# A change to a kernel

A Trainium2 kernel in raw Bass. Each change is traced through the code before it is run; then its result is given, and at the end why.

## The inputs

From the reference program:

~~~python
kernel_name = 'mk_adaln_d1_jaxref_r4_289a54'
~~~

The reference program's inputs, by name, type and shape:

~~~text
L0_attn_hidden_states: float32 [2, 2048, 512]
L0_attn_q_w: float32 [512, 512]
L0_attn_q_b: float32 [512]
L0_attn_k_w: float32 [512, 512]
L0_attn_k_b: float32 [512]
L0_attn_v_w: float32 [512, 512]
L0_attn_v_b: float32 [512]
L0_attn_o_w: float32 [512, 512]
L0_attn_o_b: float32 [512]
L0_ffn_lut: float32 [16]
L0_ffn_gate_idx: int32 [1376, 512]
L0_ffn_up_idx: int32 [1376, 512]
L0_ffn_down_idx: int32 [512, 1376]
L0_c: float32 [2, 512]
L0_wmod: float32 [512, 3072]
~~~

## The kernel

This version passes the check below. Parts that the changes do not touch are left out, as marked.

~~~python
from contextlib import ExitStack
import concourse.bass as bass
from concourse import mybir
ALU = mybir.AluOpType
ACT = mybir.ActivationFunctionType
AX = mybir.AxisListType
F32 = mybir.dt.float32
F16 = mybir.dt.float16
U32 = mybir.dt.uint32
I32 = mybir.dt.int32
RMAX = bass.bass_isa.ReduceOp.max
P = 128
BATCHES, SEQ, HID = 2, 2048, 512
HEADS = 16
HEAD = HID // HEADS
INTER = 1376
TABLE = 16
KC = HID // P
GROUP = 512
TILES = GROUP // P
GROUPS = BATCHES * SEQ // GROUP
PER_BATCH = SEQ // GROUP
FC = -(-INTER // P)
TAIL = INTER - (FC - 1) * P
OUTS = 2 * TILES + KC
LN_EPS = 1e-5
ATTN_EPS = 1e-6
# ... lines 28 to 35 stand in the diff
    ("pick", "r", "m1", "b", 5), ("pick", "c", "m1", "d", 7), ("leaf", "b", 4, None, 8), ("leaf", "d", 5, None, 9),
    ("pick", "r", "m2", "c", 9), ("pick", "b", "m1", "d", 11), ("leaf", "c", 6, None, 12), ("leaf", "d", 7, None, 13),
    ("bit", "m0", 8, None, 15), ("pick", "c", "m1", "d", 15), ("pick", "b", "m2", "c", 17),
    ("pick", "r", "m0", "b", 18), ("store", None, "r", None, 19),
]
LOOK_BUFS = ("r", "b", "c", "d", "m0", "m1", "m2")
STEPS = len(LOOK_STEPS)
C_MAX, C_AMAX, C_POW, C_INV = 0, 8, 16, 24
S_K, S_V, S_Q, S_H1, S_H2, S_LUT, S_M0, S_M1 = range(8)
C_SPLIT, C_INV_K, C_INV_V, C_INV_Q, C_NEG_Q, C_INV_G, C_HID, C_INV_D, C_INV_O, C_TMP = 32, 33, 34, 35, 36, 37, 38, 39, 40, 42
def adaln_kernel(nc, x, qwT, qb, kwT, kb, vwT, vb, owT, ob, lut, gateT, upT, downT, cT, wmod, out):
    with ExitStack() as ctx:
# ... lines 48 to 68 left out
        w_ffn = sb("w_ffn", [P, PIECES * GROUP], U32)
# ... lines 70 to 73 left out
        xn2 = part(arena, 2 * tile_w, F32, TILES, HID)
        ffn = w_ffn[:, :].bitcast(F16).rearrange("p (j w k n h) -> p j w k n h", j=FC, w=PARTS, k=KC, h=2)
        ffn_idx = w_ffn[:, :].bitcast(I32).rearrange("p (j w k n) -> p j w k n", j=FC, w=PARTS, k=KC)
# ... lines 77 to 85 left out
        hid_f = sb("hid_f", [P, 2, GROUP], F32)
        att_T = [hid_f[:, 0].rearrange("p (k n) -> p k n", k=KC), part(look_flat, tile_w, F32, KC, P)]
        m_tmp = [hid_f[:, 1], part(look_flat, tile_w + HID, F32, 1, HID)[:, 0]]
        xg = sb("xg", [P, 2, TILES, HID], F32)
        h = sb("h", [P, 2, 2, KC, GROUP], F16)
        q0 = h[:, 0].rearrange("p a b c -> p (a b c)").bitcast(F32).rearrange("p (k n) -> p k n", k=KC)
# ... lines 92 to 112 left out
        ga_row = sb("ga_row", [P, BATCHES, HID], F32)
        gb_row = sb("gb_row", [P, BATCHES, HID], F32)
# ... lines 115 to 129 left out
        stats = sb("stats", [P, TILES, 6], F32)
        mv = sb("mv", [P, TILES, 2], F32)
        ve = sb("ve", [P, TILES], F32)
        rstd = sb("rstd", [P, TILES], F32)
        nmr = sb("nmr", [P, TILES], F32)
        half = sb("half", [P, TILES], F32)
# ... lines 136 to 144 left out
        consts, silu_done, rep_done, cols_done, rows_done, rows_read = sems(
            "consts silu_done rep_done cols_done rows_done rows_read")
        maxed, reduced, dve_step, pool_step, h1_ready, q_ready, obga_ready, w_split = sems(
            "maxed reduced dve_step pool_step h1_ready q_ready obga_ready w_split")
        att_done, attT_done, attT_read, m_done, m_read, m_ready = sems(
            "att_done attT_done attT_read m_done m_read m_ready")
        x_in = [sem("x_in0"), sem("x_in1")]
        stats_raw, stats_done, ve_done, rstd_done, nmr_done, xn_done = sems(
            "stats_raw stats_done ve_done rstd_done nmr_done xn_done")
        xT_done, h_f_done, h_done, proj_done = sems("xT_done h_f_done h_done proj_done")
        k_read, k_neg, k_pos, k_act, kp_done, v_read = sems("k_read k_neg k_pos k_act kp_done v_read")
        q_neg, q_read, q_act, qp_done, qp_out = sems("q_neg q_read q_act qp_done qp_out")
        kv_done, kv_read = sems("kv_done kv_read")
        look, looked = sems("look looked")
        waited = sem("waited")
        q0_in, q_in, qs_done, z_done, z_read, rec_done, qn_f_done, qn_hi_done, qn_done = sems(
            "q0_in q_in qs_done z_done z_read rec_done qn_f_done qn_hi_done qn_done")
# ... lines 162 to 169 left out
        xv = x.rearrange("b (g t p) d -> (b g) p t d", t=TILES, p=P)
        ov = out.rearrange("b (g t p) d -> (b g) p t d", t=TILES, p=P)
        def chunked(w, k=KC):
            return w.rearrange("(k p) n -> p k n", k=k)
        def flat(v):
            return v.rearrange("p k n -> p (k n)")
        def c1(i):
            return sc[:, bass.ds(i, 1)]
        def rows_of(j):
            return P if j < FC - 1 else TAIL
        def last_use(j):
            return j - 1 if j >= 2 else -j
        def wait_apart(eng, s, n):
            eng.wait_ge(s, n)
            eng.sem_inc(waited, 1)
# ... lines 185 to 190 stand in the diff
                eng.sem_inc(s, n)
        @block.sync
        def _(sp):
            primed(sp, ((qp_out, 16),))
            sp.dma_start(ct, chunked(cT)).then_inc(c_in, 16)
            sp.dma_start(lut_f, lut.partition_broadcast(P)).then_inc(lut_in, 16)
            def load_mod(m):
                sp.dma_start(mod_raw[m], chunked(wmod[:, m * HID:(m + 1) * HID])).then_inc(mod_in[m], 16)
            load_mod(1)
            load_mod(0)
            sp.dma_start(xg[:, 0], xv[0]).then_inc(x_in[0], 16)
# ... lines 202 to 204 left out
            for row, src in ((kb_row[:], kb), (vb_row[:], vb), (obga[:, 0], ob), (obga[:, 1], ob)):
                sp.dma_start(row, src.partition_broadcast(P)).then_inc(rows_in, 16)
# ... lines 207 to 225 left out
            for j in range(4, FC):
                if j == FC - 1:
                    sp.wait_ge(consts, 2)
                load_indices(j, idx_rest)
            def stage_a(g, par, load):
                if load:
                    sp.wait_ge(xT_done, 4 * g + 4)
                    sp.dma_start(xg[:, par], xv[g + 2]).then_inc(x_in[par], 16)
                sp.wait_ge(qp_done, 4 * g + 8)
                sp.dma_start(qp_dram[g], flat(qp[:])).then_inc(qp_out, 16)
            stage_a(0, 0, True)
            with sp.Fori(0, 2) as pair:
                for par in (1, 0):
                    stage_a(2 * pair + (2 - par), par, True)
            stage_a(5, 1, True)
# ... lines 241 to 244 left out
            stage_a(6, 0, False)
            sp.wait_ge(proj_done, OUTS * 7 + 2 * OUTS)
            sp.wait_ge(qp_out, 16 * 7 + 16)
            sp.dma_start(flat(q0), qp_dram[0]).then_inc(q0_in, 16)
            stage_a(7, 1, False)
# ... lines 250 to 274 left out
        def _(pool):
            primed(pool, ((h_done, 4), (kp_done, 4), (qp_done, 4), (nmr_done, 2), (qn_done, 4), (h2_done, 4),
                          (nmr2_done, 2), (hid_done, FC), (y_done, 4)))
# ... lines 278 to 291 left out
            def all_max(n, count):
                pool.wait_ge(maxed, count)
                pool.partition_all_reduce(c1(C_AMAX + n), c1(C_MAX + n), P, RMAX).then_inc(reduced, 1)
                pool.wait_ge(reduced, count)
# ... lines 296 to 305 left out
            def xn_a(n, par):
                norm(n, stats_done, ve_done, rstd_done, nmr_done)
                for t in range(TILES):
                    pool.tensor_scalar(xg[:, par, t], xg[:, par, t], rstd[:, t:t + 1], nmr[:, t:t + 1],
                                       ALU.mult, ALU.add).then_inc(xn_done, 1)
            def h_lo_a(n, par, c):
                pool.wait_ge(h_f_done, 4 * n + c + 5)
                pool.tensor_tensor(h[:, par, 1, c], h_f[:, c % 2], h[:, par, 0, c], ALU.subtract).then_inc(h_done, 1)
            def kp_out(g, t):
                pool.wait_ge(k_act, 4 * g + t + 1)
                pool.tensor_tensor(kp[:, t % 2], k_e, kp[:, t % 2], ALU.add).then_inc(kp_done, 1)
# ... lines 317 to 332 stand in the diff
                pool.wait_ge(qn_hi_done, k)
                pool.tensor_tensor(qn[:, 1, c], qn_f[:, c % 2], qn[:, 0, c], ALU.subtract).then_inc(qn_done, 1)
            def xob(n, par):
                wait_apart(pool, x_in[par], 64 + 16 * (n // 2 + 1))
                wait_apart(pool, obga_ready, n // PER_BATCH + 1)
                for t in range(TILES):
                    pool.tensor_tensor(xg[:, par, t], xg[:, par, t], obga[:, n // PER_BATCH], ALU.add).then_inc(xob_done, 1)
            def xn_b(n, par, rows):
                norm(n, stats2_done, ve2_done, rstd2_done, nmr2_done)
                wait_apart(pool, x2T_done, 4 * n + 4)
                for t in range(TILES):
# ... lines 344 to 349 left out
            norm(0, stats_done, ve_done, rstd_done, nmr_done)
            all_max(S_K, 2)
            all_max(S_H1, 3)
            all_max(S_V, 4)
            for c in range(KC):
                h_lo_a(0, 0, c)
            pool.wait_ge(h_done, 8)
            all_max(S_Q, 5)
            def h2_max():
                pool.wait_ge(xn_done, 4 * 1 + 4)
                all_max(S_H2, 6)
# ... lines 361 to 379 stand in the diff
            def hid_lo(g, j):
                m, i = rows_of(j), j % 2
                pool.wait_ge(hid_hi_done, FC * g + j + 1)
                pool.tensor_tensor(hid[0:m, i, 1], hid_f[0:m, i], hid[0:m, i, 0], ALU.subtract).then_inc(hid_done, 1)
            def stage_b(g, par, more, extra={}):
                n, np = g + 1, 1 - par
                before = {1: [lambda: qn_lo(n, 0)], 2: [lambda: qn_lo(n, 1)], 3: [lambda: qn_lo(n, 2), lambda: xob(n, np)],
                          4: [lambda: qn_lo(n, 3)], 9: [lambda: h_lo_b(n, np, 1)], 10: [lambda: h_lo_b(n, np, 3)]}
                after = {6: [lambda: xn_b(n, np, xn2)], 8: [lambda: h_lo_b(n, np, 0)], 9: [lambda: h_lo_b(n, np, 2)]}
                for j in range(FC):
                    if more:
                        run(before, j)
                    hid_lo(g, j)
                    if more:
                        run(after, j)
                    run(extra, j)
                for t in range(TILES):
# ... lines 397 to 409 left out
        def _(act):
            primed(act, ((h_f_done, 4), (k_pos, 4), (q_read, 4), (z_read, 4), (h2_f_done, 4),
# ... lines 412 to 417 left out
            def h_a(n, par, c):
                b = n // PER_BATCH
                act.wait_ge(xT_done, 4 * n + c + 1)
                act.wait_ge(h_done, 4 * n + c + 3)
                if c == 0:
                    act.wait_ge(proj_done, OUTS * n + OUTS)
                h_chunk(par, c, h_f_done, modm[:, 0, c, bass.ds(b, 1)], modm[:, 1, c, bass.ds(b, 1)])
            def v_out(g, t):
                act.wait_ge(proj_done, OUTS * g + 2 * t + 2 + 2 * OUTS)
# ... lines 427 to 430 left out
            def k_acts(g, t):
                act.wait_ge(k_read, 4 * g + t + 1)
                act.wait_ge(kp_done, 4 * g + t + 4)
                act.wait_ge(kv_done, 4 * g + t + 3)
                act.activation(k_e, k_t, ACT.Relu, scale=-1.0).then_inc(k_neg, 1)
                act.activation(kp[:, t % 2], k_t, ACT.Relu).then_inc(k_pos, 1)
                act.wait_ge(k_neg, 4 * g + t + 1)
                act.activation(k_e, k_e, ACT.Exp, scale=-1.0).then_inc(k_act, 1)
            def q_acts(g, c):
                act.wait_ge(proj_done, OUTS * g + 2 * TILES + c + 1 + 2 * OUTS)
                act.wait_ge(qp_done, 4 * g + c + 4)
                if c == 0:
                    act.wait_ge(qp_out, 16 * g + 16)
                src = bank[2 + c]
                act.activation(q_e, src[:], ACT.Relu, bias=qb_neg[:, c:c + 1], scale=c1(C_NEG_Q)).then_inc(q_neg, 1)
# ... lines 446 to 460 stand in the diff
                act.wait_ge(z_done, k)
                act.wait_ge(qn_done, k + 2)
                act.activation(qn_f[:, c % 2], bank[c % 2][:], ACT.Copy, bias=ATTN_EPS / SEQ).then_inc(z_read, 1)
            def qn_hi(n, c):
                act.wait_ge(qn_f_done, 4 * n + c + 1)
                if c == 0:
                    act.wait_ge(o_done, 4 * n + 4)
                act.activation(qn[:, 0, c], qn_f[:, c % 2], ACT.Copy).then_inc(qn_hi_done, 1)
            def h_b(n, par, c):
                b = n // PER_BATCH
                act.wait_ge(x2T_done, 4 * n + c + 5)
                act.wait_ge(h2_done, 4 * n + c + 3)
                if c == 0:
                    act.wait_ge(up_done, FC * n + FC)
                h_chunk(par, c, h2_f_done, modm[:, 2, c, bass.ds(b, 1)], modm[:, 3, c, bass.ds(b, 1)])
            def row_out(i):
                act.wait_ge(rows_done, i + 1)
                act.activation((ga_row, gb_row)[i // 2][:, i % 2], bank[ROW_BANK[i]][:], ACT.Copy).then_inc(rows_read, 1)
            act.wait_ge(nmr_done, 4)
            for t in range(TILES):
                act.activation(xg[:, 0, t], xg[:, 0, t], ACT.Identity, bias=nmr[:, t:t + 1],
                               scale=rstd[:, t:t + 1]).then_inc(xn_done, 1)
            act.wait_ge(h1_ready, 1)
            for c in range(KC):
                h_a(0, 0, c)
            row_out(0)
            row_out(1)
            act.wait_ge(q_ready, 1)
            stage_a(0, 0, True, {2: [lambda: row_out(2)], 3: [lambda: row_out(3)]})
            with act.Fori(0, 2) as pair:
# ... lines 491 to 501 stand in the diff
                m = rows_of(j)
                act.wait_ge(gate_done, FC * g + j + 1)
                act.wait_ge(hid_f_done, FC * g + FC + last_use(j))
                act.activation(silu_g[0:m, j % 2], bank[6][0:m], ACT.Silu, scale=c1(C_INV_G)[0:m]).then_inc(silu_g_done, 1)
            def hid_hi(g, j):
                m, i = rows_of(j), j % 2
                act.wait_ge(hid_f_done, FC * g + j + 1 + FC)
                act.wait_ge(down_done, FC * g + FC + last_use(j))
                act.activation(hid[0:m, i, 0], hid_f[0:m, i], ACT.Copy).then_inc(hid_hi_done, 1)
            def stage_b(g, par, more):
                n, np = g + 1, 1 - par
                before = {0: [lambda: den(n, 0)], 1: [lambda: qn_hi(n, 0), lambda: den(n, 1)],
                          2: [lambda: qn_hi(n, 1), lambda: den(n, 2)], 3: [lambda: qn_hi(n, 2), lambda: den(n, 3)],
                          4: [lambda: qn_hi(n, 3)], 8: [lambda: h_b(n, np, 0)], 9: [lambda: h_b(n, np, 2)]}
                after = {8: [lambda: h_b(n, np, 1)], 9: [lambda: h_b(n, np, 3)]}
                for j in range(FC):
                    silu_gate(g, j)
                    if more:
                        run(before, j)
                    hid_hi(g, j)
                    if more:
# ... lines 523 to 531 left out
        def _(dve):
            primed(dve, ((kv_read, 2), (look, STEPS), (hid_f_done, FC), (y_read, 4)))
# ... lines 534 to 544 left out
            def absmax(src, n):
                axis = {1: AX.X, 2: AX.XY, 3: AX.XYZ}[len(src.shape) - 1]
                dve.tensor_reduce(c1(C_MAX + n), src, axis, ALU.max, apply_absolute_value=True).then_inc(maxed, 1)
            def weight(i, n, count, col):
                dve.wait_ge(reduced, count)
# ... lines 550 to 568 left out
            def stats_a(n, par):
                dve.wait_ge(x_in[par], 16 * (n // 2 + 1))
                dve.wait_ge(nmr_done, 2 * n + 2)
                for t in range(TILES):
                    dve.bn_stats(stats[:, t], xg[:, par, t]).then_inc(stats_raw, 1)
                for t in range(TILES):
# ... lines 575 to 585 left out
            dve.wait_ge(reduced, 1)
# ... lines 587 to 599 left out
            dve.wait_ge(reduced, 3)
            mod_scale(0, S_H1)
            inverse(C_INV_K, S_K)
            dve.sem_inc(h1_ready, 1)
# ... lines 604 to 612 left out
            dve.sem_inc(q_ready, 1)
            def h2_columns():
                dve.wait_ge(cols_done, 2)
                mod_columns(2, S_H2)
            def h2_scales():
                dve.wait_ge(reduced, 6)
# ... lines 619 to 625 left out
            def clamp(row):
                sign, size = hid_f[:, 0].bitcast(U32), hid_f[:, 1].bitcast(U32)
                link(dve.tensor_scalar(sign.bitcast(F32), row, 0.0, None, ALU.is_ge))
                link(dve.tensor_scalar(size, row.bitcast(U32), MAGNITUDE, None, ALU.bitwise_and))
                link(dve.tensor_scalar(sign.bitcast(F32), sign.bitcast(F32), 2.0, -1.0, ALU.mult, ALU.add))
                link(dve.scalar_tensor_tensor(row, size.bitcast(F32), 0.25, sign.bitcast(F32), ALU.max, ALU.mult))
            def look_step(p, wide, i, done):
# ... lines 633 to 637 left out
                if done + need:
                    dve.wait_ge(look, done + need)
# ... lines 640 to 651 left out
                ins.then_inc(look, 1)
            def in_twos(first, pieces):
                return [(first + p, p + 1 < pieces) for p in range(0, pieces, 2)]
            def lookup(units, before, share, shares):
                total = len(units) * STEPS
                if share == 0:
                    dve.wait_ge(look, before)
                    dve.sem_clear(look)
                for i in range(total * share // shares, total * (share + 1) // shares):
                    p, wide = units[i // STEPS]
                    look_step(p, wide, i % STEPS, i // STEPS * STEPS)
            def k_out(g, t):
                dve.wait_ge(proj_done, OUTS * g + 2 * t + 1 + 2 * OUTS)
                dve.wait_ge(k_pos, 4 * g + t + 4)
                dve.scalar_tensor_tensor(k_t, bank[2 + 2 * t % 4][:], c1(C_INV_K), kb_row[:],
                                         ALU.mult, ALU.add).then_inc(k_read, 1)
            def kv_sum(g):
                dve.wait_ge(kv_done, 4 * g + 8)
                for i in range(2):
                    acc = kv[:, g // PER_BATCH, 2 * i:2 * i + 2]
                    dve.wait_ge(kv_read, 2 * g + i + 1)
                    dve.tensor_tensor(acc, acc, kv_bank[i], ALU.add).then_inc(kv_read, 1)
            def stage_a(g, par, more, look=None, extra={}):
                if more:
                    stats_a(g + 1, 1 - par)
                for o in range(OUTS):
                    run(extra, (o, 0))
                    if o < 2 * TILES and o % 2 == 0:
                        k_out(g, o // 2)
                    run(extra, o)
                    if o == OUTS - 1:
                        kv_sum(g)
                    if look:
                        units, before, share, shares = look
                        lookup(units, before, share + o, shares)
            def m_att(b):
                link(dve.tensor_scalar(ksq[:, b], kv[:, b, :, P], 1.0 / SEQ, None, ALU.mult))
                link(dve.tensor_scalar(krec[:], kv[:, b, :, P], 1e-30, None, ALU.max))
                link(dve.reciprocal(krec[:], krec[:]))
                for c in range(KC):
                    a = kv[:, b, c, 0:P]
                    link(dve.scalar_tensor_tensor(a, a, krec[:, c:c + 1], vb_row[:, c * P:(c + 1) * P], ALU.mult, ALU.add))
                    link(dve.tensor_tensor(a, a, same_head[:], ALU.mult))
                dve.sem_inc(att_done, 1)
            def m_attT(b):
                dve.wait_ge(attT_done, b + 1)
                dve.tensor_copy(att_T[b], bank[0][:].rearrange("p (k n) -> p k n", k=KC)).then_inc(attT_read, 1)
            def m_out(b, c):
                dve.wait_ge(m_done, b * KC + c + 1)
                dve.tensor_tensor(m_full[:, b * KC + c], bank[(c + 1) % 2][:], ga_row[:, b], ALU.mult).then_inc(m_read, 1)
            def m_max(b):
                dve.wait_ge(m_read, b * KC + KC)
                absmax(m_full[:, b * KC:b * KC + KC], S_M0 + b)
            def m_scale(b):
                dve.wait_ge(reduced, 7 + b)
                pow2(S_M0 + b)
                link(dve.tensor_scalar(c1(C_SPLIT), c1(C_INV + S_M0 + b), 2.0 ** 13, None, ALU.mult))
                link(dve.tensor_scalar(c1(C_INV_O + b), c1(C_POW + S_M0 + b), 2.0 ** -29, None, ALU.mult))
            def m_cut(b, c):
                c = b * KC + c
                link(dve.tensor_scalar(m_tmp[b], m_full[:, c], c1(C_SPLIT), None, ALU.mult))
                link(dve.tensor_copy(m_split[:, c, 0], m_tmp[b]))
                link(dve.tensor_tensor(m_split[:, c, 1], m_tmp[b], m_split[:, c, 0], ALU.subtract))
            def o_bias(b):
                link(dve.tensor_tensor(obga[:, b], obga[:, b], ga_row[:, b], ALU.mult))
                dve.sem_inc(obga_ready, 1)
            def qs_all(n, q, s, count):
                dve.wait_ge(s, count)
                for c in range(KC):
                    dve.tensor_scalar(q[:, c], q[:, c], ksq[:, n // PER_BATCH, c:c + 1], None, ALU.mult).then_inc(qs_done, 1)
            def qn_full(n, q, c):
                k = 4 * n + c + 1
                dve.wait_ge(z_read, k + 4)
                dve.reciprocal(qn_f[:, c % 2], qn_f[:, c % 2]).then_inc(rec_done, 1)
                dve.wait_ge(rec_done, k)
                dve.scalar_tensor_tensor(qn_f[:, c % 2], q[:, c], 2.0 ** 15, qn_f[:, c % 2],
                                         ALU.mult, ALU.mult).then_inc(qn_f_done, 1)
            def x1_tile(n, par, t):
                k = 4 * n + t + 1
                dve.wait_ge(o_done, k + 4)
                dve.wait_ge(xob_done, k)
                dve.scalar_tensor_tensor(xg[:, par, t], bank[t % 2][:], c1(C_INV_O + n // PER_BATCH), xg[:, par, t],
                                         ALU.mult, ALU.add).then_inc(x1_done, 1)
                dve.wait_ge(x1_done, k)
                if t == 0:
                    dve.wait_ge(nmr2_done, 2 * n + 2)
                dve.bn_stats(stats[:, t], xg[:, par, t]).then_inc(stats2_raw, 1)
                wait_apart(dve, stats2_raw, k)
# ... lines 740 to 772 stand in the diff
                dve.wait_ge(silu_g_done, k + 1)
                dve.wait_ge(up_done, k + 2 * FC)
                dve.wait_ge(hid_done, FC * g + FC + last_use(j))
                dve.scalar_tensor_tensor(hid_f[0:m, i], bank[7][0:m], c1(C_HID)[0:m], silu_g[0:m, i],
                                         ALU.mult, ALU.mult).then_inc(hid_f_done, 1)
            def y_tile(g, t):
                k = 4 * g + t + 1
                dve.wait_ge(y_done, k + 2)
                dve.scalar_tensor_tensor(y_t[:, t % 2], bank[2 + t][:], c1(C_INV_D), gb_row[:, g // PER_BATCH],
                                         ALU.mult, ALU.mult).then_inc(y_read, 1)
            def stage_b(g, par, more, load, looks=False, extra={}, early={}):
                n, np = g + 1, 1 - par
                before = {5: [lambda: x1_tile(n, np, 1)], 6: [lambda: x1_tile(n, np, 3)]}
                after = {0: [lambda: qn_full(n, qp, 0)], 1: [lambda: qn_full(n, qp, 1)], 2: [lambda: qn_full(n, qp, 2)],
                         3: [lambda: qn_full(n, qp, 3)], 4: [lambda: x1_tile(n, np, 0)], 5: [lambda: x1_tile(n, np, 2)]}
                for j in range(FC):
                    if more:
                        run(before, j)
                    run(early, j)
                    hid_full(g, j)
                    if more:
                        run(after, j)
                    run(extra, j)
# ... lines 796 to 802 stand in the diff
                        if j == FC - 2:
                            dve.wait_ge(look, LOOK_B0 * STEPS)
                            dve.sem_inc(looked, 1)
                dve.wait_ge(down_done, FC * g + 2 * FC)
                for t in range(TILES):
                    y_tile(g, t)
            qs_all(1, qp, q_in, 16)
            stage_b(0, 0, True, True, True)
            stage_b(1, 1, True, True, extra={
                2: [lambda: m_att(1)], 6: [lambda: m_attT(1)], 7: [lambda: m_out(1, 2), lambda: m_out(1, 3), lambda: m_max(1)],
                8: [lambda: m_scale(1)], 9: [lambda: m_cut(1, 0), lambda: m_cut(1, 1)],
                10: [lambda: m_cut(1, 2), lambda: m_cut(1, 3), lambda: dve.sem_inc(m_ready, 1)]},
                early={7: [lambda: m_out(1, 0), lambda: m_out(1, 1)]})
# ... lines 816 to 821 left out
        def _(pe):
            primed(pe, ((proj_done, 2 * OUTS), (kv_done, 4), (o_done, 4), (x2T_done, 4), (up_done, 2 * FC), (down_done, FC)))
            def three(dst, pairs, start=True, stop=True):
                last = None
                for i, ((a_hi, a_lo), (b_hi, b_lo)) in enumerate(pairs):
                    first, end = start and i == 0, stop and i == len(pairs) - 1
                    pe.matmul(dst, a_hi, b_hi, start=first, stop=False)
# ... lines 829 to 831 left out
            def turn(src, c, done):
                for t in range(TILES):
                    last = pe.transpose(bank[c % 2][:, t * P:(t + 1) * P], src[:, t, c * P:(c + 1) * P], ident[:])
                last.then_inc(done, 1)
            def xT_a(n, par, c):
                if c == 0:
                    pe.wait_ge(xn_done, 4 * n + 4)
                pe.wait_ge(h_f_done, 4 * n + c + 3)
                turn(xg[:, par], c, xT_done)
            def out_a(g, par, o):
                if o == 0:
                    pe.wait_ge(h_done, 4 * g + 8)
# ... lines 844 to 850 left out
                if o < 2 * TILES:
# ... lines 852 to 854 left out
                else:
                    c = o - 2 * TILES
                    pairs = [((whi[:, 2, k, c * P:(c + 1) * P], wlo[:, 2, k, c * P:(c + 1) * P]), (hi, lo))
                             for k, (hi, lo) in enumerate(h_chunks)]
                three(bank[2 + o % 4][:], pairs).then_inc(proj_done, 1)
            def kv_a(g, t):
                pe.wait_ge(kp_done, 4 * g + t + 5)
                pe.wait_ge(v_read, 4 * g + t + 1)
                if t == 0:
                    pe.wait_ge(kv_read, 2 * g + 2)
                for c in range(KC):
                    n = P + 1
                    at = (c % 2) * n
# ... lines 868 to 891 stand in the diff
                    last = pe.transpose(bank[0][:, c * P:(c + 1) * P], kv[:, b, c, 0:P], ident[:])
                last.then_inc(attT_done, 1)
            def m_prod(b, c):
                if c == 0:
                    pe.wait_ge(ow_in[b], 16)
                    pe.wait_ge(attT_read, b + 1)
                    if b == 0:
                        pe.wait_ge(h_f_done, 4 * 6 + 4 + 4)
                    else:
                        pe.wait_ge(x1_done, 4 * 2 + 4)
                elif c > 1:
                    pe.wait_ge(m_read, b * KC + c - 1)
                pe.matmul(bank[(c + 1) % 2][:], att_T[b][:, c], owt[b][:, c], start=True, stop=True).then_inc(m_done, 1)
            def z_piece(n, q, c):
                pe.wait_ge(qs_done, 4 * n + c + 1)
                if c < 2:
                    pe.wait_ge(h2_f_done, 4 * n + c + 3)
                else:
                    pe.wait_ge(z_read, 4 * n + c + 3)
                pe.matmul(bank[c % 2][:], same_head[:], q[:, c], start=True, stop=True).then_inc(z_done, 1)
            def o_piece(n, t):
                b = n // PER_BATCH
                if t == 0:
                    pe.wait_ge(m_ready, b + 1)
                    pe.wait_ge(qn_done, 4 * n + 8)
                if t < 2:
                    pe.wait_ge(z_read, 4 * n + 3 + t + 4)
                else:
                    pe.wait_ge(x1_done, 4 * n + t - 1)
                pairs = [((qn[:, 0, c, t * P:(t + 1) * P], qn[:, 1, c, t * P:(t + 1) * P]),
                          (m_split[:, b * KC + c, 0], m_split[:, b * KC + c, 1])) for c in range(KC)]
                three(bank[t % 2][:], pairs).then_inc(o_done, 1)
# ... lines 924 to 940 left out
            def row(i, s):
# ... lines 942 to 950 left out
            xT_a(0, 0, 0)
            xT_a(0, 0, 1)
            pe.wait_ge(rep_done, BATCHES * KC)
            row(0, 2)
            row(1, 2)
            xT_a(0, 0, 2)
            xT_a(0, 0, 3)
            pe.wait_ge(rows_read, 2)
            def row_b(b):
                pe.wait_ge(h_f_done, 4 + 3 + b)
                row(2 + b, 5)
            def columns_b():
# ... lines 963 to 980 stand in the diff
                m = rows_of(j)
                pairs = [((ffn[:, j, w, k, 0:m, 0], ffn[:, j, w, k, 0:m, 1]), (h[:, par, 0, k], h[:, par, 1, k]))
                         for k in range(KC)]
                return three(dst[0:m], pairs)
            def gate(g, par, j):
                if j == 0:
                    pe.wait_ge(h2_done, 4 * g + 8)
                pe.wait_ge(silu_g_done, FC * g + j + 1)
                gate_up(g, par, j, 0, bank[6]).then_inc(gate_done, 1)
            def up(g, par, j):
                pe.wait_ge(hid_f_done, FC * g + FC + j)
                gate_up(g, par, j, 1, bank[7]).then_inc(up_done, 1)
            def down(g, j):
                m, i = rows_of(j), j % 2
                pe.wait_ge(hid_done, FC * g + j + 1 + FC)
# ... lines 996 to 998 left out
                for t in range(TILES):
                    pairs = [((hid[0:m, i, 0, t * P:(t + 1) * P], hid[0:m, i, 1, t * P:(t + 1) * P]),
                              (w_down[0:m, :, 0], w_down[0:m, :, 1]))]
                    last = three(bank[2 + t][:], pairs, start=(j == 0), stop=(j == FC - 1))
                last.then_inc(down_done, 1)
            def stage_b(g, par, more, before={}, after={}, looks=False):
                n, np = g + 1, 1 - par
                b_attn = {0: [lambda: z_piece(n, qp, 0)], 1: [lambda: z_piece(n, qp, 1)], 2: [lambda: z_piece(n, qp, 2)],
                          3: [lambda: z_piece(n, qp, 3)], 5: [lambda: o_piece(n, 1)], 6: [lambda: o_piece(n, 3)],
                          8: [lambda: t_piece(n, xn2, 0)], 9: [lambda: t_piece(n, xn2, 2)]}
                a_attn = {4: [lambda: o_piece(n, 0)], 5: [lambda: o_piece(n, 2)], 8: [lambda: t_piece(n, xn2, 1)],
                          9: [lambda: t_piece(n, xn2, 3)]}
                for j in range(FC):
                    if looks and j >= FC - 2:
                        pe.wait_ge(looked, j - (FC - 2) + 3)
# ... lines 1014 to 1016 left out
                    if more:
# ... lines 1018 to 1021 left out
                    if more:
                        run(a_attn, j)
                    run(after, j)
                if more:
                    gate(g + 1, np, 0)
                down(g, FC - 1)
# ... lines 1028 to 1032 left out
            stage_b(1, 1, True,
                    {7: [lambda: m_prod(1, 0), lambda: m_prod(1, 1)], 8: [lambda: pe.wait_ge(m_read, 2 * KC)]},
                    {6: [lambda: m_turn(1)], 7: [lambda: m_prod(1, 2), lambda: m_prod(1, 3)]})
# ... lines 1036 to 1067 left out
~~~

## The check

Each version is built for the chip and then run in the instruction-level simulator with its race detector on. The run must end, and the outputs must be finite and agree with the reference within bounds. A version can fail by a data race, a semaphore race, a deadlock, NaN or inf, wrong values, a read of memory that it has not written, or a refusal by the build. The simulator fills memory that was never written with NaN and refuses most reads of bytes that still belong to an earlier tile. The race detector takes semaphore waits and drains, with what follows from them, as order. Queue order serves between TensorE's matmuls and transposes, except in the row-tile case below; on another engine it does not order a compute instruction's write after an earlier compute instruction's read, whatever the distance. It also counts as data races, when nothing orders them, two engines on one PSUM bank and 32-partition quadrant, reads included; two matmuls from different row tiles of one tiling mode into one bank and quadrant; and two Pool instructions in which different Q7 cores both read or both write the same 16 partitions, the cores being counted from each operand's start partition. A wait on an engine's compute instruction covers its earlier compute instructions. Most reads of SBUF or PSUM bytes last written under another tensor's name are refused, padding included.

## Change 1, to the kernel above

~~~diff
--- before.py
+++ after.py
@@ -28,8 +28,9 @@
 EXPONENT, MAGNITUDE = 0x7F800000, 0x7FFFFFFF
 PARTS = 3
 PIECES = FC * PARTS
-LOOK_0, LOOK_PAIR, LOOK_5, LOOK_6 = 6, 7, 4, 3
-LOOK_B0 = PIECES - LOOK_0 - 2 * LOOK_PAIR - LOOK_5 - LOOK_6
+LOOK_0, LOOK_PAIR, LOOK_5, LOOK_6, LOOK_7 = 5, 7, 4, 2, 2
+LOOK_A = LOOK_0 + 2 * LOOK_PAIR + LOOK_5 + LOOK_6 + LOOK_7
+LOOK_B0 = PIECES - LOOK_A
 LOOK_STEPS = [
     ("bit", "m1", 2, None, 0), ("bit", "m2", 4, None, 0), ("ones", "m0", None, None, 0),
     ("leaf", "b", 1, None, 3), ("leaf", "r", 0, None, 3), ("leaf", "c", 2, None, 3), ("leaf", "d", 3, None, 3),
@@ -185,6 +186,7 @@
         def run(extra, at):
             for piece in extra.get(at, ()):
                 piece()
+        XN_SLOT, XT_SLOT, M_LATE = 3, 5, 1
         ROW_BANK, COL_BANK = (2, 3, 0, 1), (7, 0)
         def primed(eng, pairs):
             for s, n in pairs:
@@ -317,16 +319,16 @@
             def qp_sum(g, c):
                 pool.wait_ge(q_act, 4 * g + c + 1)
                 pool.tensor_tensor(qp[:, c], q_e, qp[:, c], ALU.add).then_inc(qp_done, 1)
-            def stage_a(g, par, more, extra={}):
+            def stage_a(g, par, more, extra={}, late=0):
                 for o in range(OUTS):
                     if o < 2 * TILES and o % 2 == 1:
                         kp_out(g, o // 2)
-                    if more and o == 4:
+                    if more and o == XN_SLOT:
                         xn_a(g + 1, 1 - par)
                     if o >= 2 * TILES:
                         qp_sum(g, o - 2 * TILES)
-                    if more and 7 <= o < 11:
-                        h_lo_a(g + 1, 1 - par, o - 7)
+                    if more and 0 <= o - late - XT_SLOT - 1 < KC:
+                        h_lo_a(g + 1, 1 - par, o - late - XT_SLOT - 1)
                     run(extra, o)
             def qn_lo(n, c):
                 k = 4 * n + c + 1
@@ -361,19 +363,18 @@
             def clear_tail():
                 pool.wait_ge(cols_done, 2)
                 pool.memset(w_ffn[:, (FC - 1) * PARTS * GROUP:PIECES * GROUP], 0).then_inc(consts, 1)
-            stage_a(0, 0, True, {5: [h2_max, clear_tail]})
+            stage_a(0, 0, True, {4: [h2_max, clear_tail]})
             with pool.Fori(0, 2) as pair:
                 for par in (1, 0):
                     stage_a(2 * pair + (2 - par), par, True)
             stage_a(5, 1, True)
             def m0_max():
-                pool.wait_ge(h_done, 4 * 7 + 8)
-                pool.wait_ge(qp_done, 4 * 6 + 8)
+                pool.wait_ge(xn_done, 4 * 7 + 4)
+                pool.wait_ge(kp_done, 4 * 6 + 3 + 4)
                 all_max(S_M0, 7)
-            stage_a(6, 0, True, {11: [m0_max]})
-            stage_a(7, 1, False, {2: [lambda: xob(0, 0)], 6: [lambda: qn_lo(0, 0)], 8: [lambda: qn_lo(0, 1)],
-                                  10: [lambda: qn_lo(0, 2)]})
-            qn_lo(0, 3)
+            stage_a(6, 0, True, {6: [m0_max]}, M_LATE)
+            stage_a(7, 1, False, {2: [lambda: xob(0, 0)], 5: [lambda: qn_lo(0, 0)], 7: [lambda: qn_lo(0, 1)],
+                                  9: [lambda: qn_lo(0, 2)], 10: [lambda: qn_lo(0, 3)]})
             xn_b(0, 0, xg[:, 1])
             for c in range(KC):
                 h_lo_b(0, 0, c)
@@ -446,15 +447,15 @@
                 act.activation(qp[:, c], src[:], ACT.Relu, bias=qb_col[:, c:c + 1], scale=c1(C_INV_Q)).then_inc(q_read, 1)
                 act.wait_ge(q_neg, 4 * g + c + 1)
                 act.activation(q_e, q_e, ACT.Exp, scale=-1.0).then_inc(q_act, 1)
-            def stage_a(g, par, more, extra={}):
+            def stage_a(g, par, more, extra={}, late=0):
                 for o in range(OUTS):
                     if o < 2 * TILES and o % 2 == 1:
                         k_acts(g, o // 2)
                         v_out(g, o // 2)
                     if o >= 2 * TILES:
                         q_acts(g, o - 2 * TILES)
-                    if more and 6 <= o < 10:
-                        h_a(g + 1, 1 - par, o - 6)
+                    if more and 0 <= o - late - XT_SLOT < KC:
+                        h_a(g + 1, 1 - par, o - late - XT_SLOT)
                     run(extra, o)
             def den(n, c):
                 k = 4 * n + c + 1
@@ -491,11 +492,10 @@
                 for par in (1, 0):
                     stage_a(2 * pair + (2 - par), par, True)
             stage_a(5, 1, True)
-            stage_a(6, 0, True)
-            stage_a(7, 1, False, {4: [lambda: den(0, 0)], 5: [lambda: den(0, 1)], 6: [lambda: qn_hi(0, 0)],
-                                  7: [lambda: den(0, 2)], 8: [lambda: qn_hi(0, 1)], 9: [lambda: den(0, 3)],
-                                  10: [lambda: qn_hi(0, 2)]})
-            qn_hi(0, 3)
+            stage_a(6, 0, True, late=M_LATE)
+            stage_a(7, 1, False, {3: [lambda: den(0, 0)], 4: [lambda: den(0, 1)], 5: [lambda: qn_hi(0, 0), lambda: den(0, 2)],
+                                  7: [lambda: qn_hi(0, 1), lambda: den(0, 3)], 9: [lambda: qn_hi(0, 2)],
+                                  10: [lambda: qn_hi(0, 3)]})
             for c in range(KC):
                 h_b(0, 0, c)
             def silu_gate(g, j):
@@ -740,33 +740,36 @@
                 dve.bn_aggr(mv[:, t], stats[:, t]).then_inc(stats2_done, 1)
             dve.wait_ge(idx_first, 6 * 16)
             pair_steps = -(-LOOK_PAIR // 2) * STEPS
-            stage_a(0, 0, True, (in_twos(0, LOOK_0), STEPS, 0, OUTS), {4: [h2_columns], 5: [h2_scales]})
-            dve.wait_ge(look, LOOK_0 // 2 * STEPS)
-            dve.sem_inc(look, pair_steps - LOOK_0 // 2 * STEPS)
+            stage_a(0, 0, True, (in_twos(0, LOOK_0), STEPS, 0, OUTS), {3: [h2_columns], 5: [h2_scales]})
+            steps_0 = -(-LOOK_0 // 2) * STEPS
+            dve.wait_ge(look, steps_0)
+            dve.sem_inc(look, pair_steps - steps_0)
             dve.wait_ge(idx_rest, (FC - 2) * 3 * 16)
             with dve.Fori(0, 2) as pair:
                 units = in_twos(LOOK_PAIR * pair + LOOK_0, LOOK_PAIR)
                 for par in (1, 0):
                     stage_a(2 * pair + (2 - par), par, True, (units, pair_steps, (1 - par) * OUTS, 2 * OUTS))
-            stage_a(5, 1, True, (in_twos(LOOK_0 + 2 * LOOK_PAIR, LOOK_5), pair_steps, 0, OUTS))
+            stage_a(5, 1, True, (in_twos(LOOK_0 + 2 * LOOK_PAIR, LOOK_5), pair_steps, 0, OUTS),
+                    {1: [lambda: m_att(0)], 4: [lambda: m_attT(0)]})
             dve.wait_ge(look, LOOK_5 // 2 * STEPS)
             dve.sem_inc(looked, 1)
             dve.wait_ge(rows_read, 4)
-            stage_a(6, 0, True, ([(LOOK_0 + 2 * LOOK_PAIR + LOOK_5 + p, False) for p in range(LOOK_6)],
-                                 LOOK_5 // 2 * STEPS, 0, OUTS),
-                    {(0, 0): [lambda: m_att(0)], 1: [lambda: clamp(ga_row[:, 0])], 2: [lambda: m_attT(0)],
-                     4: [lambda: m_out(0, 0)], 5: [lambda: m_out(0, 1)],
-                     6: [lambda: m_out(0, 2)], 7: [lambda: m_out(0, 3)], 8: [lambda: m_max(0), lambda: o_bias(0)]})
-            dve.wait_ge(look, LOOK_6 * STEPS)
+            first_6 = LOOK_A - LOOK_7 - LOOK_6
+            stage_a(6, 0, True, ([(first_6 + p, False) for p in range(LOOK_6)], LOOK_5 // 2 * STEPS, 0, OUTS),
+                    {0: [lambda: clamp(ga_row[:, 0])], 2: [lambda: m_out(0, 0)], 3: [lambda: m_out(0, 1)],
+                     4: [lambda: m_out(0, 2)], 5: [lambda: m_out(0, 3), lambda: m_max(0)], 6: [lambda: o_bias(0)],
+                     8: [lambda: m_scale(0)], 9: [lambda: m_cut(0, 0)], 10: [lambda: m_cut(0, 1)], 11: [lambda: m_cut(0, 2)]})
+            stage_a(7, 1, False, ([(first_6 + LOOK_6 + p, False) for p in range(LOOK_7)], LOOK_6 * STEPS, 0, OUTS),
+                    {0: [lambda: m_cut(0, 3), lambda: dve.sem_inc(m_ready, 1)], 1: [lambda: qs_all(0, q0, q0_in, 16)],
+                     3: [lambda: qn_full(0, q0, 0)], 5: [lambda: qn_full(0, q0, 1)], 7: [lambda: qn_full(0, q0, 2)],
+                     9: [lambda: qn_full(0, q0, 3)], 10: [lambda: x1_tile(0, 0, 0)], 11: [lambda: x1_tile(0, 0, 1)]})
+            x1_tile(0, 0, 2)
+            x1_tile(0, 0, 3)
+            for row in (ga_row[:, 1], gb_row[:, 0], gb_row[:, 1]):
+                clamp(row)
+            o_bias(1)
+            dve.wait_ge(look, LOOK_7 * STEPS)
             dve.sem_inc(looked, 1)
-            stage_a(7, 1, False, extra={
-                0: [lambda: m_scale(0), lambda: m_cut(0, 0)], 1: [lambda: m_cut(0, 1)], 2: [lambda: qs_all(0, q0, q0_in, 16)],
-                3: [lambda: m_cut(0, 2)], 4: [lambda: m_cut(0, 3), lambda: dve.sem_inc(m_ready, 1)],
-                5: [lambda: qn_full(0, q0, 0)], 6: [lambda: clamp(ga_row[:, 1])], 7: [lambda: qn_full(0, q0, 1)],
-                8: [lambda: o_bias(1), lambda: clamp(gb_row[:, 0])], 10: [lambda: clamp(gb_row[:, 1])], 9: [lambda: qn_full(0, q0, 2)]})
-            qn_full(0, q0, 3)
-            for t in range(TILES):
-                x1_tile(0, 0, t)
             def hid_full(g, j):
                 m, i = rows_of(j), j % 2
                 k = FC * g + j + 1
@@ -796,7 +799,7 @@
                     if load and j == FC - 2:
                         qs_all(n + 1, qp, q_in, 16 * (n + 1))
                     if looks and j < FC - 1:
-                        lookup([(PIECES - LOOK_B0 + p, False) for p in range(LOOK_B0)], LOOK_6 * STEPS, j, FC - 1)
+                        lookup([(PIECES - LOOK_B0 + p, False) for p in range(LOOK_B0)], LOOK_7 * STEPS, j, FC - 1)
                         if j == 5:
                             dve.wait_ge(look, LOOK_B0 // 2 * STEPS)
                             dve.sem_inc(looked, 1)
@@ -868,24 +871,22 @@
                     last = pe.matmul(bank[6 + c // 2][:, at:at + n], kp[:, t % 2, c * P:(c + 1) * P], v_one[:, t % 2, c],
                                      start=(t == 0 and c % 2 == 0), stop=(t == TILES - 1), skip_group_check=True)
                 last.then_inc(kv_done, 1)
-            def stage_a(g, par, more, extra={}, late=False, first=False):
+            def stage_a(g, par, more, extra={}, late=0, first=False):
                 for o in range(OUTS):
                     if first and o in (0, 1, 2 * TILES):
                         pe.wait_ge(w_split, min(o + 1, 3))
                     out_a(g, par, o)
                     if first and o == 3:
-                        pe.wait_ge(reduced, 3)
+                        pe.wait_ge(maxed, 3)
                     if o in (3, 5, 7, 9):
                         kv_a(g, (o - 3) // 2)
-                    if more and 6 <= o - late < 10:
-                        if late and o == 7:
-                            pe.wait_ge(m_read, KC)
-                        xT_a(g + 1, 1 - par, o - late - 6)
+                    if more and 0 <= o - late - XT_SLOT < KC:
+                        xT_a(g + 1, 1 - par, o - late - XT_SLOT)
                     run(extra, o)
             def m_turn(b):
                 pe.wait_ge(att_done, b + 1)
                 if b == 0:
-                    pe.wait_ge(h_f_done, 4 * 6 + 3 + 4)
+                    pe.wait_ge(h_f_done, 4 * 5 + 3 + 4)
                 else:
                     pe.wait_ge(x1_done, 4 * 2 + 3)
                 for c in range(KC):
@@ -963,18 +964,19 @@
                 pe.wait_ge(rows_read, 3)
                 columns(2, 4)
             stage_a(0, 0, True, {0: [lambda: row_b(0)], 1: [lambda: row_b(1)], 2: [columns_b], 3: [lambda: columns(3, 3)],
-                                 5: [lambda: pe.wait_ge(reduced, 6), lambda: pe.wait_ge(rows_read, 4)]}, first=True)
+                                 4: [lambda: pe.wait_ge(maxed, 6), lambda: pe.wait_ge(rows_read, 4)]}, first=True)
             with pe.Fori(0, 2) as pair:
                 for par in (1, 0):
                     stage_a(2 * pair + (2 - par), par, True)
-            stage_a(5, 1, True)
-            stage_a(6, 0, True, {1: [lambda: m_turn(0)], 3: [lambda: m_prod(0, 0)], 4: [lambda: m_prod(0, 1)],
-                                 5: [lambda: m_prod(0, 2)], 6: [lambda: m_prod(0, 3)]}, late=True)
-            stage_a(7, 1, False, {2: [lambda: pe.wait_ge(h_f_done, 4 * 8 + 4)],
-                                  3: [lambda: z_piece(0, q0, 0)], 4: [lambda: z_piece(0, q0, 1)],
-                                  6: [lambda: z_piece(0, q0, 2)], 8: [lambda: z_piece(0, q0, 3)]})
-            for t in range(TILES):
-                o_piece(0, t)
+            stage_a(5, 1, True, {2: [lambda: m_turn(0)], 4: [lambda: pe.wait_ge(attT_read, 1)]})
+            stage_a(6, 0, True, {2: [lambda: m_prod(0, 0)], 3: [lambda: m_prod(0, 1)], 4: [lambda: m_prod(0, 2)],
+                                 5: [lambda: m_prod(0, 3), lambda: pe.wait_ge(m_read, KC)]}, M_LATE)
+            stage_a(7, 1, False, {0: [lambda: pe.wait_ge(h_f_done, 4 * 8 + 4)],
+                                  2: [lambda: z_piece(0, q0, 0)], 3: [lambda: z_piece(0, q0, 1)],
+                                  5: [lambda: z_piece(0, q0, 2)], 7: [lambda: z_piece(0, q0, 3)],
+                                  10: [lambda: o_piece(0, 0)], 11: [lambda: o_piece(0, 1)]})
+            o_piece(0, 2)
+            o_piece(0, 3)
             for c in range(KC):
                 t_piece(0, xg[:, 1], c)
             def gate_up(g, par, j, w, dst):
~~~

### Trace

1. The diff, in order.
- Constants: LOOK_0 goes from 6 to 5 and LOOK_6 from 3 to 2; LOOK_7 = 2 and LOOK_A are new.
- XN_SLOT = 3, XT_SLOT = 5 and M_LATE = 1 are new.
- Pool: slots of `xn_a` and `h_lo_a`, `clear_tail`, waits of `m0_max`, slots of `qn_lo`.
- Act: slots of `h_a`, `den` and `qn_hi`.
- DVE: `m_att(0)` and `m_attT(0)` move from group 6 to group 5. `clamp(ga_row[:, 0])` moves to slot 0 of group 6, `m_scale` and `m_cut` move to groups 6 and 7, and other clamps go behind group 7. Buffers: hid_f, kv, m_full, obga; semaphores look, looked, m_ready.
- DVE `stage_b`: the `before` of the lookup becomes LOOK_7 * STEPS.
- PE: `maxed` replaces `reduced` in two waits; `m_turn(0)` moves to group 5 with h_f_done 27; `m_prod`, `z_piece` and `o_piece` move; banks 0 and 1.

2. Lookup counts. FC = ceil(1376/128) = 11, so PIECES = 33. LOOK_A = 5 + 14 + 4 + 2 + 2 = 27, so LOOK_B0 = 6; the old sum was 6 + 14 + 4 + 3 = 27, the same. `in_twos(0, 5)` yields (0, wide), (2, wide), (4, narrow), three units, so steps_0 = 3 * STEPS, and `sem_inc(look, pair_steps - steps_0)` raises look to 4 * STEPS, which is pair_steps for seven pieces. Group 5 has 2 units; group 6 waits for 2 * STEPS; group 7 waits for LOOK_6 * STEPS = 2 * STEPS; `stage_b` waits for LOOK_7 * STEPS = 2 * STEPS. `looked` still rises once after group 5 and once after group 7. The counts close.

3. `m_turn(0)` in group 5, slot 2, writes bank 0. It waits for h_f_done 4*5+3+4 = 27. With the prime of 4, value 27 means `h_a(5, 2)` has finished, the last reader of bank 0 for group 5. The next writer of bank 0, `xT_a(6, 0, 0)`, stands at slot 5, behind `pe.wait_ge(attT_read, 1)` at slot 4. Can this circle? DVE does `m_att(0)` at slot 1 and `m_attT(0)` at slot 4; PE needs att_done at slot 2, then attT_done feeds DVE. No backward wait appears. kv[:, 0] is last summed in group 3, so `m_att(0)` has its data. Bank 0 closes.

4. What does `m_attT(0)` write? `dve.tensor_copy(att_T[b], ...)` with `att_T = [hid_f[:, 0]..., ...]`. So the transposed attention matrix of batch 0 lies in hid_f[:, 0] from group 5, slot 4, until `m_prod(0, 0..3)` has read it as `att_T[b][:, c]`. Those reads now stand in group 6, at slots 2, 3, 4 and 5.

5. Does something else write hid_f[:, 0] in between? In group 6, slot 0, DVE runs `clamp(ga_row[:, 0])`, whose first line is `sign, size = hid_f[:, 0].bitcast(U32), hid_f[:, 1].bitcast(U32)`. It writes `sign` by `is_ge` and again by `mult, add`. That is the whole of hid_f[:, 0]: 512 fp32 per partition, the same bytes as att_T[0]. Before the change the clamp stood at slot 1 of group 6 and `m_attT(0)` at slot 2, so the scratch use came first. Now it comes second, and nothing rewrites att_T[0] afterwards.

6. Does any wait order the clamp with the PE reads? `m_prod(0, 0)` waits for ow_in, `attT_read` >= 1 and h_f_done >= 32. attT_read 1 comes from `m_attT(0)` in group 5, before the clamp; h_f_done comes from Act's `h_a(6, 3)`, also issued in group 5. `m_prod(0, 1)` has c = 1, so it takes neither branch and adds no wait.
On the DVE side the clamp has `link` and earlier waits, among them proj_done for o = 0 in `k_out(6, 0)`, and k_pos. The first m_done wait is in `m_out(0, 0)` at slot 2, after the clamp.

7. Could the bank waits of `out_a` order it? Lines 844 to 850 are left out. They guard banks 2 + o % 4; for o = 0 to 3 in group 6 the previous users are the q outputs of group 5, read by Act. The earliest DVE release issued after the clamp is `k_out(6, 1)` at slot 2, whose bank 4 is written again only by o = 6. `m_prod(0, 0)` and `m_prod(0, 1)` come behind o = 2 and o = 3. A release by `k_out(6, 0)` would not help, as it is issued before the clamp. The bank accesses thus give no reason for a wait that covers the clamp. The DVE writes and the first PE reads of hid_f[:, 0] have no order: a data race on SBUF.

8. The later products: `m_prod(0, 2)` waits for m_read 1, incremented by `m_out(0, 0)` behind the clamp. It is therefore ordered, and reads signs of ±1 where it should read attention values. The values are wrong there on any schedule, but that shows only when outputs are compared.

9. Remaining places. `m0_max` waits for xn_done 32 (slot 3, group 7's x) and kp_done 31, which is 4 + 24 + 3, reached by `kp_out(6, 2)` at slot 5; it runs at slot 6. `m_scale(0)` at slot 8 waits for reduced 7, fed by `m_max(0)` at slot 5. No cycle.
`xT_a(7, 0, 0)` at slot 6 stands behind `pe.wait_ge(m_read, KC)`, so the banks of the products are free.
`m_tmp[0]` = hid_f[:, 1] is first used by `m_cut` at slot 9, after the clamp, on the same engine with linked steps.

10. Group 7. `o_piece(0, 0)` at slot 10 needs qn_done 8. Pool's `qn_lo(0, 3)` is at slot 10, Act's `qn_hi(0, 3)` at slot 10, DVE's `qn_full(0, 3)` at slot 9, Act's `den(0, 3)` at slot 7 and PE's `z_piece(0, q0, 3)` at slot 7. Each points to an equal or earlier slot. `den(0, 3)` needs qn_done 6, from `qn_lo(0, 1)` at slot 7, fed by `qn_hi(0, 1)`, which stands before it on Act. No deadlock. m_ready comes at slot 0.

11. `maxed` in place of `reduced` on PE: the absolute maximum is finished when maxed counts it, and with it the earlier DVE instructions that use the bank; the partition reduce works on `sc` in SBUF. This closes.

12. Weighing. The certain fault is that `clamp(ga_row[:, 0])` overwrites att_T[0] between its writing and its use. It appears first as unordered access between the clamp's writes and the reads of `m_prod(0, 0)` and `m_prod(0, 1)`, which the race detector should report while the simulation runs; wrong values in m_full would follow. The forecast is a data race in SBUF on hid_f[:, 0].

Verdict before the run: it fails with a data race (chance of passing: 3 in 100).

### Result

The version failed with a data race.

~~~text
RaceCondition: Single-core race (core 0)
READ(hid_f) without proper synchronization with prior op WRITE(hid_f) which is DVE instruction #442, but this READ is only synchronized with DVE instructions through #430.
Prior Instruction I-3619 : DVE TensorScalarPtr wait:S[dve_step]>=60 out=[dt.float32@hid_f_set:[[1024, 128], [1, 512]]] in=[dt.float32@hid_f_set:[[1024, 128], [1, 512]], 2, -1] op0=AluOpType.mult reverse0=False op1=AluOpType.add reverse1=False apply_transpose=False is_tensor_scalar_addr=False is_scalar_tensor_tensor=False is_tensor_tensor_scan=False negate_second_output=False  update:S[dve_step]++1
Current Instruction I-6132 :  PE Matmult wait:S[h_f_done]>=32 out=[dt.float32@bank1_set:[[512, 128], [1, 512]]] in=[dt.float32@qn_set:[[2048, 128], [1, 512]], dt.float32@hid_f_set:[[1024, 128], [1, 128]]] start_tensor_calc=True stop_tensor_calc=True tile_size=(128, 128) tile_position=(0, 0)  update:S[m_done]++1
~~~

## Trying a fix

Steps 4 to 6 found it: DVE #442 is the `mult`, `add` write of `sign` in `clamp(ga_row[:, 0])`; the Matmult I-6132 into bank1 reads `att_T[0]`, covered only through #430. The scratch use must precede `m_attT(0)`, behind `rows_read`; an added wait alone would leave the signs.

~~~diff
--- before.py
+++ after.py
@@ -750,12 +750,12 @@
                 for par in (1, 0):
                     stage_a(2 * pair + (2 - par), par, True, (units, pair_steps, (1 - par) * OUTS, 2 * OUTS))
+            dve.wait_ge(rows_read, 4)
             stage_a(5, 1, True, (in_twos(LOOK_0 + 2 * LOOK_PAIR, LOOK_5), pair_steps, 0, OUTS),
-                    {1: [lambda: m_att(0)], 4: [lambda: m_attT(0)]})
+                    {0: [lambda: clamp(ga_row[:, 0])], 1: [lambda: m_att(0)], 4: [lambda: m_attT(0)]})
             dve.wait_ge(look, LOOK_5 // 2 * STEPS)
             dve.sem_inc(looked, 1)
-            dve.wait_ge(rows_read, 4)
             first_6 = LOOK_A - LOOK_7 - LOOK_6
             stage_a(6, 0, True, ([(first_6 + p, False) for p in range(LOOK_6)], LOOK_5 // 2 * STEPS, 0, OUTS),
-                    {0: [lambda: clamp(ga_row[:, 0])], 2: [lambda: m_out(0, 0)], 3: [lambda: m_out(0, 1)],
+                    {2: [lambda: m_out(0, 0)], 3: [lambda: m_out(0, 1)],
                      4: [lambda: m_out(0, 2)], 5: [lambda: m_out(0, 3), lambda: m_max(0)], 6: [lambda: o_bias(0)],
                      8: [lambda: m_scale(0)], 9: [lambda: m_cut(0, 0)], 10: [lambda: m_cut(0, 1)], 11: [lambda: m_cut(0, 2)]})
~~~

The clamp now ends before `m_att(0)` and `m_attT(0)`, so `att_T[0]` stays intact until the four products have read it, and `attT_read` orders those reads. `rows_read` reaches 4 through Act's group 0, so the earlier wait closes no circle. The later clamps follow every `m_out(0, c)` and `m_cut(0, c)`. The remaining risk is a second fault in groups 6 and 7 that this one hid, likely around left-out buffers or loads. Chance of passing: 80 in 100.

The patched version passed the check.

The run confirms that the version passes the check with the clamp in group 5 (the patched version was not run on a chip). The patch cures the fault: the scratch use comes before the copy, so the products read the matrix. The change's early `m_att(0)`, `m_turn(0)` and `m_attT(0)` stay in place. Given up are the clamp's place in group 6 and the later `rows_read` wait. No hunk was tested alone.

## Why change 1 failed

The deciding rule is from the check's text: semaphore waits and drains, with what follows from them, order the engines. A wait on a compute instruction's increment covers that instruction and its engine's earlier compute instructions, with what these had waited for; the clamp came behind the counted `tensor_copy`. Before the change the clamp stood ahead of `m_attT(0)`, so `attT_read` covered it and the matrix was written last.

A chip would be harmed (not run): `m_prod(0, 2)` waits for an increment behind the clamp, so it reads signs on every schedule.

The trace in hindsight. The forecast was right. Steps 4 to 6 decided it. Two slips carry no weight. Step 2: "`looked` still rises once after group 5 and once after group 7"; the old second increment came after group 6, before `stage_a(7, ...)`. Step 9: "`xT_a(7, 0, 0)`"; with g = 6 and par = 0 the call is `xT_a(7, 1, 0)`. Step 7 rested partly on the omitted waits of `out_a`; the message settles that up to `m_prod(0, 0)` they do not cover the clamp, and says nothing of `m_prod(0, 1)`. Step 11 rested on omitted calls of `absmax` (its definition is printed); the patched version keeps both `maxed` waits and passes. Step 8's wrong values were not seen in a run; the patched version lacks that fault, because its clamp precedes the copy.

To carry over. When a step that stores a result in shared scratch moves earlier, list every other user of those bytes up to the result's last read, and check that each writer among them comes before the store and that the consumer's wait covers the store.
